# A change to a kernel

A Trainium2 kernel in Tile for eight cores. Each change is traced through the code before it is run; then its result is given, and at the end why.

## The inputs

From the reference program:

~~~python
kernel_name = 'mk_perceiver_d1_seqx_r4_47a45c'
~~~

The reference program's inputs, by name, type and shape, before any split over the cores:

~~~text
x: bfloat16 [16, 64, 256]
ctx_1024: bfloat16 [16, 256, 256]
L0_xattn_Wq: bfloat16 [256, 256]
L0_xattn_bq: bfloat16 [256]
L0_xattn_Wk: bfloat16 [256, 256]
L0_xattn_bk: bfloat16 [256]
L0_xattn_Wv: bfloat16 [256, 256]
L0_xattn_bv: bfloat16 [256]
L0_xattn_Wo: bfloat16 [256, 256]
L0_xattn_bo: bfloat16 [256]
L0_attn_W_qkv: bfloat16 [768, 256]
L0_attn_b_qkv: bfloat16 [768]
L0_attn_W_lat: bfloat16 [16, 16]
L0_attn_b_lat: bfloat16 [16]
L0_attn_W_proj: bfloat16 [256, 256]
L0_attn_b_proj: bfloat16 [256]
L0_ffn_router_w: bfloat16 [256, 8]
L0_ffn_router_b: bfloat16 [8]
L0_ffn_expert_up: bfloat16 [8, 1024, 256]
L0_ffn_expert_down: bfloat16 [8, 256, 1024]
~~~

## The kernel

This version passes the check below.

~~~python
import numpy as np
import ml_dtypes
import concourse.bass as bass
import concourse.tile as tile
from concourse import mybir
BF = mybir.dt.bfloat16
F32 = mybir.dt.float32
ACT = mybir.ActivationFunctionType
ALU = mybir.AluOpType
AX = mybir.AxisListType
NK = 256.0
EPS = 1e-5
NSPIN = 6
NP = 3
MS, MA = 36.57, 0.4286
def input_shard_spec():
    ax = ("core_a", "core_b", "hbm")
    return {"x": (ax, None, None), "ctx_1024": (ax, None, None)}
def _window_counts():
    s, w = 64, 7
    half = w // 2
    cnt = np.zeros((s, s), np.float64)
    for i in range(s):
        a, b = max(0, i - half), min(s, i + half + 1)
        for k in range(a, b):
            cnt[i, k] += 1
        pad = w - (b - a)
        if pad > 0:
            cnt[i, s - 1 if a == 0 else 0] += pad
    return cnt
def _consts():
    bf = ml_dtypes.bfloat16
    p = np.arange(128)
    parts = {}
    parts["ident"] = np.eye(128)
    e = np.zeros((128, 2, 128))
    for c in range(2):
        e[p % 32 == c, c, :] = -1.0
    parts["E"] = e.reshape(128, 256)
    e2 = np.zeros((128, 2, 2, 64))
    for b in range(2):
        for c in range(2):
            e2[p % 32 == 16 * b + 2 * c, b, c, :] = -1.0
    parts["E2"] = e2.reshape(128, 256)
    q = np.arange(64)
    isel = np.zeros((2, 64, 2, 64))
    isel[:, q, :, q] = 1.0
    parts["isel"] = isel.reshape(128, 128)
    cnt = _window_counts()
    lm = np.where(cnt > 0, np.log(np.maximum(cnt, 1)), -30000.0)
    hi = lm.astype(bf).astype(np.float64)
    lo = np.where(cnt > 0, lm - hi, 0.0)
    parts["lm"] = np.tile(np.concatenate([hi, lo], 0), (1, 2))
    parts["bm"] = (p[:, None] // 16 == np.arange(8)[None, :]).astype(np.float64)
    off, cols, o = {}, [], 0
    for k, v in parts.items():
        off[k] = o
        o += v.shape[1]
        cols.append(v)
    off["ident"] = 0
    cb = np.concatenate(cols, 1).astype(np.float32).astype(bf)
    cf = np.zeros((128, 4), np.float32)
    cf[:, 0] = np.where((p // 16) % 2 == 0, 0.25, 0.0)
    cf[:, 1] = np.where((p // 16) % 2 == 1, 0.25, 0.0)
    return cb, off, cf
def kernel(tc, ins, outs):
    nc = tc.nc
    v, a, pe, gp = nc.vector, nc.scalar, nc.tensor, nc.gpsimd
    out = outs[0]
    cb_np, off, cf_np = _consts()
    cb_d = nc.inline_tensor(cb_np, name="cb_const")
    cf_d = nc.inline_tensor(cf_np, name="cf_const")
    with tc.sbuf_pool(name="w", bufs=1) as wp, tc.sbuf_pool(name="t", bufs=2) as tp, \
            tc.psum_pool(name="big", bufs=5) as bigp, tc.psum_pool(name="sm", bufs=2) as smp, \
            tc.psum_pool(name="res", bufs=1) as resp:
        def big(shape, dt=F32):
            return bigp.tile(shape, dt, tag="big", name="big")
        def sm(shape, dt=F32):
            return smp.tile(shape, dt, tag="sm", name="sm")
        x_sb = wp.tile([128, 256], BF, name="x_sb")
        nc.sync.dma_start(out=x_sb[:], in_=ins["x"].rearrange("b s d -> (b s) d"))
        ctxT = wp.tile([128, 2, 512], BF, name="ctxT")
        nc.sync.dma_start_transpose(out=ctxT[:], in_=ins["ctx_1024"].rearrange("b s d -> (b s) d"))
        def loadw(name, key, eng, n=2):
            t = wp.tile([128, n, 256], BF, name=name)
            src = ins[key] if key else ins["ctx_1024"].rearrange("b s d -> (b s) d")
            eng.dma_start(out=t[:], in_=src.rearrange("(c p) d -> p c d", p=128))
            return t
        cb = wp.tile([128, cb_np.shape[1]], BF, name="cb")
        cf = wp.tile([128, 4], F32, name="cf")
        bqr = wp.tile([1, 256], BF, name="bqr")
        nc.scalar.dma_start(out=cb[:, 0:128], in_=cb_d[:, 0:128])
        wq = loadw("wq", "L0_xattn_Wq", nc.scalar)
        wk = loadw("wk", "L0_xattn_Wk", nc.scalar)
        nc.sync.dma_start(out=cf[:], in_=cf_d[:, :])
        nc.sync.dma_start(out=bqr[:], in_=ins["L0_xattn_bq"][:].unsqueeze(0))
        ctxn = loadw("ctxn", None, nc.sync, 4)
        wv = loadw("wv", "L0_xattn_Wv", nc.sync)
        wqkv = loadw("wqkv", "L0_attn_W_qkv", nc.sync, 6)
        nc.sync.dma_start(out=cb[:, 128:], in_=cb_d[:, 128:])
        wo = wp.tile([128, 2, 256], BF, name="wo")
        for r in range(2):
            nc.sync.dma_start(out=wo[:, r, :], in_=ins["L0_xattn_Wo"].rearrange("(x r d) n -> r x d n", r=2, d=16)[r])
        ones = wp.tile([128, 256], BF, name="ones")
        v.memset(ones[:], 1.0)
        rows = wp.tile([128, 10, 256], BF, name="rows")
        v.memset(rows[:], 0.0)
        mhalf = wp.tile([128, 1], F32, name="mhalf")
        v.memset(mhalf[:], -0.5)
        ecst = wp.tile([128, 8], F32, name="ecst")
        v.memset(ecst[:], float(np.e))
        nkc = wp.tile([128, 1], BF, name="nkc")
        v.memset(nkc[:], -1.0 / NK)
        warm = wp.tile([128, 1], F32, name="warm")
        warm2 = wp.tile([128, 1], F32, name="warm2")
        gp.tensor_tensor(out=warm2[:], in0=ecst[:, 0:1], in1=mhalf[:], op=ALU.pow)
        def spin(ps, n):
            w = ps.shape[-1]
            for _ in range(n):
                pe.matmul(ps, lhsT=ones[:, 0:128], rhs=ones[:, 0:w], start=True, stop=True)
        wprojT = wp.tile([128, 2, 256], BF, name="wprojT")
        nc.sync.dma_start_transpose(out=wprojT[:], in_=ins["L0_attn_W_proj"][:, :])
        upT, dnT = [], []
        for e in range(8):
            u = wp.tile([128, 2, 1024], BF, name=f"up{e}")
            nc.sync.dma_start_transpose(out=u[:], in_=ins["L0_ffn_expert_up"][e])
            d = wp.tile([128, 8, 256], BF, name=f"dn{e}")
            nc.sync.dma_start_transpose(out=d[:], in_=ins["L0_ffn_expert_down"][e])
            upT.append(u)
            dnT.append(d)
        ident = cb[:, off["ident"]:off["ident"] + 128]
        E = cb[:, off["E"]:off["E"] + 256].rearrange("p (c k) -> p c k", c=2)
        E2 = cb[:, off["E2"]:off["E2"] + 256].rearrange("p (b c k) -> p b c k", b=2, c=2)
        isel = cb[:, off["isel"]:off["isel"] + 128]
        lm = cb[:, off["lm"]:off["lm"] + 128]
        bm = cb[:, off["bm"]:off["bm"] + 8]
        def layernorm(src, name):
            st = tp.tile([128, 6], F32, tag="st", name="st")
            v.bn_stats(out=st[:], in_=src)
            mv = tp.tile([128, 2], F32, tag="mv", name="mv")
            v.bn_aggr(out=mv[:], in_=st[:])
            ve = tp.tile([128, 1], F32, tag="ve", name="ve")
            v.tensor_scalar(out=ve[:], in0=mv[:, 1:2], scalar1=EPS, scalar2=None, op0=ALU.add)
            rs = tp.tile([128, 1], F32, tag="rs", name="rs")
            gp.tensor_tensor(out=rs[:], in0=ve[:], in1=mhalf[:], op=ALU.pow)
            xh = tp.tile([128, 256], BF, tag="xh", name="xh")
            v.tensor_scalar(out=xh[:], in0=src, scalar1=mv[:, 0:1], scalar2=rs[:], op0=ALU.subtract, op1=ALU.mult)
            ps = sm([128, 2, 128], BF)
            for c in range(2):
                pe.transpose(ps[:, c, :], xh[:, c * 128:(c + 1) * 128], ident)
            xT = wp.tile([128, 2, 128], BF, name=name)
            v.tensor_copy(out=xT[:], in_=ps[:])
            return xT
        order = tc.manual_schedule(engines={mybir.EngineType.PE, mybir.EngineType.Activation, mybir.EngineType.DVE})
        order.__enter__()
        a.activation(warm[:], ones[:, 0:1], ACT.Relu)
        idle = resp.tile([128, 512], F32, tag="res", name="res")
        def wait_warm(n):
            spin(idle[:, 0:256], n)
        wait_warm(14)
        xT1 = layernorm(x_sb[:], "xT1")
        R = {k: i for i, k in enumerate(["bl", "bv", "bo", "aq", "ak", "av", "bp", "kl", "vl", "rb"])}
        gp.dma_start(out=rows[0:1, R["bv"], :], in_=ins["L0_xattn_bv"][:].unsqueeze(0))
        gp.dma_start(out=rows[0:1, R["aq"]:R["aq"] + 3, :], in_=ins["L0_attn_b_qkv"][:].rearrange("(a c d) -> a c d", a=1, c=3))
        gp.dma_start(out=rows[0:1, R["bl"], 0:128].rearrange("p (h d) -> p h d", d=16), in_=ins["L0_attn_b_lat"][:].unsqueeze(0).unsqueeze(0).to_broadcast([1, 8, 16]))
        wl = wp.tile([128, 16], BF, name="wl")
        gp.dma_start(out=wl[:], in_=ins["L0_attn_W_lat"][:, :].unsqueeze(0).to_broadcast([8, 16, 16]))
        for k, key in (("bo", "L0_xattn_bo"), ("bp", "L0_attn_b_proj")):
            gp.dma_start(out=rows[0:1, R[k], :], in_=ins[key][:].unsqueeze(0))
        gp.dma_start(out=rows[0:1, R["rb"], 0:8], in_=ins["L0_ffn_router_b"][:].unsqueeze(0))
        rw = wp.tile([128, 2, 8], BF, name="rw")
        gp.dma_start(out=rw[:], in_=ins["L0_ffn_router_w"].rearrange("(c p) e -> p c e", p=128))
        def row(k):
            return rows[:, R[k], :]
        def q_project(xT, wt, bias, name):
            ps = sm([128, 2, 128])
            for c in range(2):
                for kc in range(2):
                    pe.matmul(ps[:, c, :], lhsT=wt(kc, c), rhs=xT[:, kc, :], start=kc == 0, stop=False)
                pe.matmul(ps[:, c, :], lhsT=bias[:, c * 128:(c + 1) * 128], rhs=ones[0:bias.shape[0], 0:128], start=False, stop=True)
            q = wp.tile([128, 2, 2, 2, 64], BF, name=name)
            src = ps[:].rearrange("p c (b q) -> p c b q", b=2)
            v.tensor_scalar(out=q[:, :, :, 0, :], in0=src, scalar1=cf[:, 0:1], scalar2=None, op0=ALU.mult)
            a.activation(q[:, :, :, 1, :], src, ACT.Copy, scale=cf[:, 1:2])
            return q
        q1 = q_project(xT1, lambda kc, c: wq[:, kc, c * 128:(c + 1) * 128], bqr[:], "q1")
        kps = []
        for c in range(2):
            kps.append(big([128, 512]))
            for kc in range(2):
                pe.matmul(kps[c][:], lhsT=wk[:, kc, c * 128:(c + 1) * 128], rhs=ctxT[:, kc, :], start=kc == 0, stop=kc == 1)
        cs_ps = sm([128, 2, 2])
        for b in range(2):
            for c in range(2):
                for t in range(2):
                    pe.matmul(cs_ps[:, c, b:b + 1], lhsT=ctxn[:, b * 2 + t, c * 128:(c + 1) * 128], rhs=nkc[:], start=t == 0, stop=t == 1)
        csb = tp.tile([128, 2, 2], BF, name="csb")
        v.tensor_copy(out=csb[:], in_=cs_ps[:])
        wait_warm(1)
        mk_ps = sm([128, 2, 2])
        for c in range(2):
            for kc in range(2):
                pe.matmul(mk_ps[:, c, :], lhsT=wk[:, kc, c * 128:(c + 1) * 128], rhs=csb[:, kc, :], start=kc == 0, stop=kc == 1)
        mk = tp.tile([128, 2, 2], F32, name="mk")
        v.tensor_copy(out=mk[:], in_=mk_ps[:])
        kT = wp.tile([128, 2, 512], BF, name="kT")
        a.activation(kT[:, 0, 0:256], kps[0][:, 0:256], ACT.Identity, bias=mk[:, 0, 0:1])
        v.tensor_scalar(out=kT[:, 1, 0:256], in0=kps[1][:, 0:256], scalar1=mk[:, 1, 0:1], scalar2=None, op0=ALU.add)
        a.activation(kT[:, 0, 256:512], kps[0][:, 256:512], ACT.Identity, bias=mk[:, 0, 1:2])
        a.activation(kT[:, 1, 256:512], kps[1][:, 256:512], ACT.Identity, bias=mk[:, 1, 1:2])
        wait_warm(2)
        thl = [wp.tile([128, 4, 32], BF, name=f"thl{b}") for b in range(2)]
        low = [wp.tile([128, 4, 2], F32, name=f"low{b}") for b in range(2)]
        for b in range(2):
            gp.memset(thl[b][:], 0.0)
        def tau(b):
            return thl[b][:, :, 0:2]
        def small(tag):
            return tp.tile([128, 4, 2], F32, tag=tag, name=tag)
        mx = [wp.tile([128, 4, 2], F32, name=f"mx{b}") for b in range(2)]
        def plain_scores(b, g):
            ps = big([128, 2, 256])
            sl = slice(32 * g, 32 * g + 32)
            for c in range(2):
                pe.matmul(ps[:, c, :], lhsT=q1[sl, c, b, :, :], rhs=kT[sl, c, b * 256:(b + 1) * 256], start=True, stop=True,
                          tile_position=(32 * g, 0))
            return ps
        def row_max(b, g, ps):
            v.tensor_reduce(out=mx[b][:, g, :], in_=ps[:], axis=AX.X, op=ALU.max)
        def first_tau(b):
            dn, nu = small("dn"), small("nu")
            yield v.tensor_scalar(out=dn[:], in0=mx[b][:], scalar1=MS, scalar2=4.0, op0=ALU.mult, op1=ALU.add)
            v.scalar_tensor_tensor(out=nu[:], in0=mx[b][:], scalar=1.0 / MS, in1=mx[b][:], op0=ALU.subtract, op1=ALU.mult)
            yield v.reciprocal(out=dn[:], in_=dn[:])
            v.tensor_scalar(out=low[b][:], in0=mx[b][:], scalar1=-1.0, scalar2=-1.0 / NK, op0=ALU.add, op1=ALU.max)
            yield v.scalar_tensor_tensor(out=nu[:], in0=nu[:], scalar=MA * MS, in1=dn[:], op0=ALU.mult, op1=ALU.mult)
            yield v.tensor_tensor(out=tau(b), in0=nu[:], in1=low[b][:], op=ALU.max)
        tauT = [None, None]
        def tau_rows(b):
            ps = resp.tile([128, 128], BF, tag="res", name="res")
            pe.transpose(ps[:], thl[b][:].rearrange("p g r -> p (g r)"), ident)
            return ps
        def spread_rows(b, ps):
            tauT[b] = tp.tile([128, 128], BF, tag=f"tauT{b}", name="tauT")
            v.tensor_copy(out=tauT[b][:], in_=ps[:])
        def spread_tau(b):
            spread_rows(b, tau_rows(b))
        def scores(b):
            pss = [big([128, 2, 2, 128]) for g in range(4)]
            for c in range(2):
                for kc in range(2):
                    k0 = b * 256 + kc * 128
                    for g in range(4):
                        sl = slice(32 * g, 32 * g + 32)
                        pe.matmul(pss[g][:, c, kc, :], lhsT=kT[sl, c, k0:k0 + 128], rhs=q1[sl, c, b, :, :], start=True, stop=False, tile_position=(32 * g, 0))
                    for g in range(4):
                        sl = slice(32 * g, 32 * g + 32)
                        pe.matmul(pss[g][:, c, kc, :], lhsT=E[sl, c, :], rhs=tauT[b][sl, :], start=False, stop=True, tile_position=(32 * g, 0))
            return pss
        def kept(b, g, ps, on_dve=False):
            pt = tp.tile([128, 2, 2, 128], BF, tag=f"pt{b}{g}", name="pt")
            if on_dve:
                v.tensor_scalar(out=pt[:], in0=ps[:], scalar1=0.0, scalar2=None, op0=ALU.max)
            else:
                a.activation(pt[:], ps[:], ACT.Relu)
            return pt
        def support(b, g, pt):
            ct = tp.tile([128, 2, 2, 128], BF, tag=f"ct{b}{g}", name="ct")
            v.tensor_scalar(out=ct[:], in0=pt[:], scalar1=0.0, scalar2=None, op0=ALU.is_gt)
            return ct
        def sums(g, fs, pts):
            for i in range(2):
                for c in range(2):
                    for kc in range(2):
                        pe.matmul(fs[:, i, g, c:c + 1], lhsT=pts[i][:, c, kc, :], rhs=ones[:, 0:1], start=kc == 0, stop=kc == 1)
        def newton(b, fs, p):
            cn, w_, l_, lw = small("cn"), small("w_"), small("l_"), small("lw")
            yield v.reciprocal(out=cn[:], in_=fs[:, 1])
            yield v.scalar_tensor_tensor(out=w_[:], in0=fs[:, 0], scalar=1.0, in1=cn[:], op0=ALU.subtract, op1=ALU.mult)
            yield v.scalar_tensor_tensor(out=w_[:], in0=w_[:], scalar=1.4 if p == 0 else 1.0, in1=tau(b), op0=ALU.mult, op1=ALU.add)
            v.tensor_scalar(out=l_[:], in0=tau(b), scalar1=1.0 / NK, scalar2=None, op0=ALU.add)
            yield v.tensor_tensor(out=tau(b), in0=w_[:], in1=low[b][:], op=ALU.max)
            if p < NP - 2:
                v.scalar_tensor_tensor(out=lw[:], in0=fs[:, 0], scalar=1.0, in1=l_[:], op0=ALU.is_ge, op1=ALU.mult)
                yield v.scalar_tensor_tensor(out=low[b][:], in0=lw[:], scalar=-1.0 / NK, in1=low[b][:], op0=ALU.add, op1=ALU.max)
        v17 = wp.tile([128, 4, 16, 17], BF, name="v17")
        gp.memset(v17[:], 1.0)
        def values(b):
            ps = big([128, 2, 256])
            for t in range(2):
                for kc in range(2):
                    pe.matmul(ps[:, t, :], lhsT=ctxT[:, kc, (b * 2 + t) * 128:(b * 2 + t + 1) * 128], rhs=wv[:, kc, :], start=kc == 0, stop=False)
                pe.matmul(ps[:, t, :], lhsT=ones[:, 0:128], rhs=row("bv"), start=False, stop=True)
            for t in range(2):
                a.copy(out=v17[:, b * 2 + t, :, 0:16], in_=ps[:, t].rearrange("p (h d) -> p h d", d=16))
        wlx = tp.tile([128, 8, 16], BF, name="wlx")
        gp.tensor_tensor(out=wlx[:], in0=wl[:].unsqueeze(1).to_broadcast([128, 8, 16]), in1=bm.unsqueeze(2).to_broadcast([128, 8, 16]), op=ALU.mult)
        bd = wp.tile([128, 128], BF, name="bd")
        wT = wp.tile([128, 2, 768], BF, name="wT")
        def lat_blocks():
            bd_ps = sm([128, 128], BF)
            pe.transpose(bd_ps[:], wlx[:].rearrange("p h j -> p (h j)"), ident)
            a.copy(out=bd[:], in_=bd_ps[:])
        def fold(kc, j0, nj):
            ps = big([128, nj, 128])
            for j in range(nj):
                pe.matmul(ps[:, j, :], lhsT=wqkv[:, j0 + j, kc * 128:(kc + 1) * 128], rhs=ident if j0 + j < 2 else bd[:], start=True, stop=True)
            a.copy(out=wT[:, kc, j0 * 128:(j0 + nj) * 128], in_=ps[:].rearrange("p j d -> p (j d)"))
        def fold_bias():
            col_ps = sm([128, 4])
            for i in range(4):
                src = row("ak" if i < 2 else "av")
                pe.matmul(col_ps[:, i:i + 1], lhsT=src[:, (i % 2) * 128:(i % 2 + 1) * 128], rhs=ones[:, 0:1], start=True, stop=True)
            col = tp.tile([128, 4], BF, name="col")
            a.copy(out=col[:], in_=col_ps[:])
            brow_ps = sm([1, 4, 128])
            for i in range(4):
                pe.matmul(brow_ps[0:1, i, :], lhsT=col[:, i:i + 1], rhs=bd[:], start=True, stop=False)
                pe.matmul(brow_ps[0:1, i, :], lhsT=ones[:, 0:1], rhs=row("bl")[:, 0:128], start=False, stop=True)
            a.copy(out=rows[0:1, R["kl"]:R["kl"] + 2, :].rearrange("p a d -> p (a d)"), in_=brow_ps[:].rearrange("p i d -> p (i d)"))
        ps0 = [plain_scores(0, g) for g in range(3)]
        row_max(0, 0, ps0[0])
        values(0)
        row_max(0, 1, ps0[1])
        ps0.append(plain_scores(0, 3))
        row_max(0, 2, ps0[2])
        ps1 = [plain_scores(1, 0)]
        row_max(0, 3, ps0[3])
        values(1)
        t0 = first_tau(0)
        next(t0)
        row_max(1, 0, ps1[0])
        ps1 += [plain_scores(1, 1), plain_scores(1, 2), plain_scores(1, 3)]
        next(t0)
        lat_blocks()
        row_max(1, 1, ps1[1])
        next(t0)
        next(t0)
        fold(0, 0, 4)
        fold(1, 0, 4)
        wait_warm(3)
        row_max(1, 2, ps1[2])
        spread_tau(0)
        row_max(1, 3, ps1[3])
        t1 = first_tau(1)
        next(t1)
        pss = scores(0)
        for _ in t1:
            pass
        fold(0, 4, 2)
        fold(1, 4, 2)
        fold_bias()
        halves = [(p, b) for p in range(NP) for b in range(2)]
        pv = {}
        def values_of(b, g, pts):
            for i in range(2):
                for c in range(2):
                    for r in range(2):
                        for kc in range(2):
                            pe.matmul(pv[b][64 * r:64 * r + 64, i, c * 4 + g, :], lhsT=pts[i][:, c, kc, 64 * r:64 * r + 64],
                                      rhs=v17[:, b * 2 + kc, 8 * c + 2 * g + r, :], start=kc == 0, stop=kc == 1, tile_position=(0, 64 * r))
        oT = wp.tile([128, 2, 2, 64], BF, name="oT")
        def cross_out(b):
            o = pv[b]
            cn = tp.tile([128, 8], F32, tag="ocn", name="ocn")
            v.reciprocal(out=cn[:], in_=o[:, 1, :, 16])
            d_ = tp.tile([128, 8], F32, tag="od", name="od")
            v.scalar_tensor_tensor(out=d_[:], in0=o[:, 0, :, 16], scalar=1.0, in1=cn[:], op0=ALU.subtract, op1=ALU.mult)
            t_ = tp.tile([128, 8, 16], F32, tag="ot", name="ot")
            v.tensor_tensor(out=t_[:], in0=o[:, 1, :, 0:16], in1=d_[:].unsqueeze(2).to_broadcast([128, 8, 16]), op=ALU.mult)
            o1 = tp.tile([128, 128], BF, tag="o1", name="o1")
            v.tensor_tensor(out=o1[:].rearrange("p (x d) -> p x d", d=16), in0=o[:, 0, :, 0:16], in1=t_[:], op=ALU.subtract)
            ps = resp.tile([128, 128], BF, tag="res", name="res") if b == 0 else sm([128, 128], BF)
            pe.transpose(ps[:], o1[:], ident)
            a.copy(out=oT[:, :, b, :], in_=ps[:].rearrange("p (r q) -> p r q", r=2))
        def steps(gen, n=1):
            for _ in range(n):
                next(gen, None)
        res = None
        if True:
            upd = None
            for i, (p, b) in enumerate(halves):
                last = p == NP - 1
                nxt = halves[i + 1][1] if i + 1 < len(halves) else None
                if last:
                    full = sm([128, 512])
                    pv[b] = full[:, 0:272].rearrange("p (i x d) -> p i x d", i=2, x=8)
                else:
                    full = sm([128, 512])
                    fs = full[:, 0:16].rearrange("p (i g c) -> p i g c", i=2, g=4)
                if nxt is not None:
                    spin(full[:, 272:512], NSPIN)
                add = (lambda g, pts: values_of(b, g, pts)) if last else (lambda g, pts: sums(g, fs, pts))
                pt, ct = [None] * 4, [None] * 4
                up = upd if upd is not None else iter(())
                pt[0] = kept(b, 0, pss[0])
                steps(up, 2)
                ct[0] = support(b, 0, pt[0])
                steps(up, 1)
                pt[1] = kept(b, 1, pss[1])
                ct[1] = support(b, 1, pt[1])
                steps(up, 1)
                add(0, (pt[0], ct[0]))
                pt[2] = kept(b, 2, pss[2])
                old = pss
                if nxt is not None and i > 0:
                    tauT_ps = tau_rows(nxt)
                add(1, (pt[1], ct[1]))
                ct[2] = support(b, 2, pt[2])
                if nxt is not None:
                    if i == 0:
                        tauT_ps = tau_rows(nxt)
                    spread_rows(nxt, tauT_ps)
                    pss = scores(nxt)
                add(2, (pt[2], ct[2]))
                pt[3] = kept(b, 3, old[3], on_dve=nxt is None)
                ct[3] = support(b, 3, pt[3])
                steps(up, 9)
                if nxt is None:
                    cross_out(0)
                    res = resp.tile([128, 256], F32, tag="res", name="res")
                    pe.matmul(res[:], lhsT=ident, rhs=x_sb[:], start=True, stop=False)
                    pe.matmul(res[:], lhsT=ones[:, 0:128], rhs=row("bo"), start=False, stop=False)
                add(3, (pt[3], ct[3]))
                upd = None if last else newton(b, fs, p)
            cross_out(1)
            for r in range(2):
                pe.matmul(res[:], lhsT=oT[:, r].rearrange("p b q -> p (b q)"), rhs=wo[:, r, :], start=False, stop=r == 1)
        order.__exit__(None, None, None)
        ml = wp.tile([128, 4, 32], BF, name="ml")
        gp.memset(ml[:], 0.0)
        nat = []
        for g in range(4):
            ps = big([128, 2, 2, 64])
            pe.matmul(ps[:].rearrange("p b c k -> p (b c) k"), lhsT=isel, rhs=lm[:, 0:64].unsqueeze(1).to_broadcast([128, 4, 64]), start=True, stop=True)
            nat.append(ps)
        xT2 = layernorm(res[:], "xT2")
        q2 = q_project(xT2, lambda kc, c: wT[:, kc, c * 128:(c + 1) * 128], row("aq"), "q2")
        kl_ps = sm([128, 2, 128])
        for c in range(2):
            for kc in range(2):
                pe.matmul(kl_ps[:, c, :], lhsT=wT[:, kc, 256 + c * 128:256 + (c + 1) * 128], rhs=xT2[:, kc, :], start=kc == 0, stop=False)
            pe.matmul(kl_ps[:, c, :], lhsT=row("kl")[:, c * 128:(c + 1) * 128], rhs=ones[:, 0:128], start=False, stop=True)
        klT = wp.tile([128, 2, 128], BF, name="klT")
        v.tensor_copy(out=klT[:], in_=kl_ps[:])
        vl_ps = sm([128, 256])
        for kc in range(2):
            pe.matmul(vl_ps[:], lhsT=xT2[:, kc, :], rhs=wT[:, kc, 512:768], start=kc == 0, stop=False)
        pe.matmul(vl_ps[:], lhsT=ones[:, 0:128], rhs=row("vl"), start=False, stop=True)
        vl = wp.tile([128, 16, 17], BF, name="vl")
        gp.memset(vl[:], 1.0)
        a.copy(out=vl[:, :, 0:16], in_=vl_ps[:].rearrange("p (h d) -> p h d", d=16))
        for g in range(4):
            sl = slice(32 * g, 32 * g + 32)
            ps = nat[g]
            for b in range(2):
                for c in range(2):
                    pe.matmul(ps[:, b, c, :], lhsT=q2[sl, c, b, :, :], rhs=klT[sl, c, b * 64:(b + 1) * 64], start=False, stop=True, tile_position=(32 * g, 0), skip_group_check=True)
            v.tensor_reduce(out=ml[:, g, :].rearrange("p (b r) -> p b r", b=2)[:, :, 0:4].rearrange("p b (c h) -> p b c h", h=2)[:, :, :, 0], in_=ps[:], axis=AX.X, op=ALU.max)
        ml_ps = sm([128, 128], BF)
        pe.transpose(ml_ps[:], ml[:].rearrange("p g r -> p (g r)"), ident)
        mT = tp.tile([128, 128], BF, name="mT")
        v.tensor_copy(out=mT[:], in_=ml_ps[:])
        P2 = wp.tile([128, 4, 2, 128], BF, name="P2")
        tra = []
        for g in range(4):
            ps = big([128, 2, 128])
            pe.matmul(ps[:], lhsT=lm, rhs=isel.unsqueeze(1).to_broadcast([128, 2, 128]), start=True, stop=True)
            tra.append(ps)
        for g in range(4):
            sl = slice(32 * g, 32 * g + 32)
            ps = tra[g]
            for b in range(2):
                pp = slice(64 * b, 64 * b + 64)
                tpos = (32 * g, 64 * b)
                for c in range(2):
                    pe.matmul(ps[pp, c, :], lhsT=klT[sl, c, b * 64:(b + 1) * 64], rhs=q2[sl, c, b, :, :], start=False, stop=False, tile_position=tpos, skip_group_check=True)
                    pe.matmul(ps[pp, c, :], lhsT=E2[sl, b, c, :], rhs=mT[sl, :], start=False, stop=True, tile_position=tpos, skip_group_check=True)
            a.activation(P2[:, g], ps[:], ACT.Exp)
        gl = tp.tile([128, 1], BF, name="gl")
        a.activation(gl[:], P2[:, 3, 1, 127:128], ACT.Gelu)
        o2_ps = sm([128, 16, 17])
        for b in range(2):
            pp = slice(64 * b, 64 * b + 64)
            for h in range(16):
                c, g, r = h // 8, (h % 8) // 2, h % 2
                pe.matmul(o2_ps[pp, h, :], lhsT=P2[pp, g, c, r * 64:(r + 1) * 64], rhs=vl[pp, h, :], start=True, stop=True, tile_position=(64 * b, 64 * b))
        rd = tp.tile([128, 16], F32, name="rd")
        v.reciprocal(out=rd[:], in_=o2_ps[:, :, 16])
        o2 = tp.tile([128, 16, 16], BF, name="o2")
        v.tensor_tensor(out=o2[:], in0=o2_ps[:, :, 0:16], in1=rd[:].unsqueeze(2).to_broadcast([128, 16, 16]), op=ALU.mult)
        o2T_ps = sm([128, 2, 128], BF)
        for c in range(2):
            pe.transpose(o2T_ps[:, c, :], o2[:].rearrange("p h d -> p (h d)")[:, c * 128:(c + 1) * 128], ident)
        o2T = wp.tile([128, 2, 128], BF, name="o2T")
        v.tensor_copy(out=o2T[:], in_=o2T_ps[:])
        pe.matmul(res[:], lhsT=ones[:, 0:128], rhs=row("bp"), start=False, stop=False, skip_group_check=True)
        for c in range(2):
            pe.matmul(res[:], lhsT=o2T[:, c, :], rhs=wprojT[:, c, :], start=False, stop=c == 1, skip_group_check=True)
        xT3 = layernorm(res[:], "xT3")
        acc = wp.tile([128, 256], F32, name="acc")
        a.copy(out=acc[:], in_=res[:])
        lg_ps = sm([128, 8])
        for c in range(2):
            pe.matmul(lg_ps[:], lhsT=xT3[:, c, :], rhs=rw[:, c, :], start=c == 0, stop=False)
        pe.matmul(lg_ps[:], lhsT=ones[:, 0:128], rhs=row("rb")[:, 0:8], start=False, stop=True)
        lg = tp.tile([128, 8], F32, name="lg")
        v.tensor_copy(out=lg[:], in_=lg_ps[:])
        m8 = tp.tile([128, 8], F32, name="m8")
        v.max(out=m8[:], in_=lg[:])
        df = tp.tile([128, 8], F32, name="df")
        v.tensor_scalar(out=df[:], in0=lg[:], scalar1=m8[:, 0:1], scalar2=None, op0=ALU.subtract)
        ex = tp.tile([128, 8], F32, name="ex")
        gp.tensor_tensor(out=ex[:], in0=ecst[:], in1=df[:], op=ALU.pow)
        se = tp.tile([128, 1], F32, name="se")
        v.tensor_reduce(out=se[:], in_=ex[:], axis=AX.X, op=ALU.add)
        v.reciprocal(out=se[:], in_=se[:])
        comb = wp.tile([128, 8], F32, name="comb")
        v.scalar_tensor_tensor(out=comb[:], in0=lg[:], scalar=m8[:, 1:2], in1=ex[:], op0=ALU.is_ge, op1=ALU.mult)
        v.tensor_scalar(out=comb[:], in0=comb[:], scalar1=se[:], scalar2=None, op0=ALU.mult)
        obf = wp.tile([128, 256], BF, name="obf")
        for e in range(8):
            hs = []
            for half in range(2):
                ps = big([128, 4, 128])
                for j in range(4):
                    f0 = (half * 4 + j) * 128
                    for c in range(2):
                        pe.matmul(ps[:, j, :], lhsT=upT[e][:, c, f0:f0 + 128], rhs=xT3[:, c, :], start=c == 0, stop=c == 1)
                h = tp.tile([128, 4, 128], BF, tag=f"h{half}", name="h")
                a.activation(h[:], ps[:], ACT.Gelu)
                hs.append(h)
            y = sm([128, 256])
            for j in range(8):
                pe.matmul(y[:], lhsT=hs[j // 4][:, j % 4, :], rhs=dnT[e][:, j, :], start=j == 0, stop=j == 7)
            v.scalar_tensor_tensor(out=obf[:] if e == 7 else acc[:], in0=y[:], scalar=comb[:, e:e + 1], in1=acc[:], op0=ALU.mult, op1=ALU.add)
        every = wp.tile([128, 8, 256], BF, name="every")
        with tc.collective(replica_groups=[list(range(8))], shared_outs=[every[:]], sems=1) as cc:
            (recv,) = cc.sems
            cc.remote_dma_broadcast_einops(every[:], obf[:], remote_sem=recv, repeat="R p f -> S p R f")
            cc.wait_inc(recv, 16, acquire=[every[:]])
        nc.sync.dma_start(out=out.rearrange("(r b) s d -> (b s) r d", r=8), in_=every[:])
~~~

## The check

Each version is built for the chip and then run in the instruction-level simulator with its race detector on. The run must end, and the outputs must be finite and agree with the reference within bounds. A version can fail by a data race, a semaphore race, a deadlock, NaN or inf, wrong values, a read of memory that it has not written, or a refusal by the build. The simulator fills memory that was never written with NaN and refuses most reads of bytes that still belong to an earlier tile. Tile gives a tile its slot at its first write; tiles of one tag take their slots in the order in which the code first writes them, while other ready work may be reordered; a deadlock over slots is found when the kernel is built.

## Change 1, to the kernel above

~~~diff
--- before.py
+++ after.py
@@ -10,7 +10,6 @@
 AX = mybir.AxisListType
 NK = 256.0
 EPS = 1e-5
-NSPIN = 6
 NP = 3
 MS, MA = 36.57, 0.4286
 def input_shard_spec():
@@ -151,11 +150,11 @@
             xT = wp.tile([128, 2, 128], BF, name=name)
             v.tensor_copy(out=xT[:], in_=ps[:])
             return xT
-        order = tc.manual_schedule(engines={mybir.EngineType.PE, mybir.EngineType.Activation, mybir.EngineType.DVE})
+        order = tc.manual_schedule(engines={mybir.EngineType.PE, mybir.EngineType.Activation, mybir.EngineType.DVE, mybir.EngineType.Pool})
         order.__enter__()
         a.activation(warm[:], ones[:, 0:1], ACT.Relu)
-        idle = resp.tile([128, 512], F32, tag="res", name="res")
         def wait_warm(n):
+            idle = resp.tile([128, 512], F32, tag="res", name="res")
             spin(idle[:, 0:256], n)
         wait_warm(14)
         xT1 = layernorm(x_sb[:], "xT1")
@@ -324,9 +323,11 @@
         row_max(0, 1, ps0[1])
         ps0.append(plain_scores(0, 3))
         row_max(0, 2, ps0[2])
+        wait_warm(4)
         ps1 = [plain_scores(1, 0)]
         row_max(0, 3, ps0[3])
         values(1)
+        wait_warm(3)
         t0 = first_tau(0)
         next(t0)
         row_max(1, 0, ps1[0])
@@ -338,12 +339,13 @@
         next(t0)
         fold(0, 0, 4)
         fold(1, 0, 4)
-        wait_warm(3)
+        wait_warm(4)
         row_max(1, 2, ps1[2])
         spread_tau(0)
         row_max(1, 3, ps1[3])
         t1 = first_tau(1)
         next(t1)
+        wait_warm(2)
         pss = scores(0)
         for _ in t1:
             pass
@@ -389,7 +391,7 @@
                     full = sm([128, 512])
                     fs = full[:, 0:16].rearrange("p (i g c) -> p i g c", i=2, g=4)
                 if nxt is not None:
-                    spin(full[:, 272:512], NSPIN)
+                    spin(full[:, 272:512], 9 if i < 2 else 6)
                 add = (lambda g, pts: values_of(b, g, pts)) if last else (lambda g, pts: sums(g, fs, pts))
                 pt, ct = [None] * 4, [None] * 4
                 up = upd if upd is not None else iter(())
~~~

### Trace

1. The hunks in diff order.
   - `NSPIN = 6` is removed.
   - Pool joins the `tc.manual_schedule` engine set.
   - `idle` moves into `wait_warm`: one "res" tile per call, [128, 512] F32, one PSUM bank.
   - `wait_warm(4)` is added before `ps1`, and `wait_warm(3)` after `values(1)`.
   - `wait_warm(3)` after the folds becomes 4.
   - `wait_warm(2)` is added before `scores(0)`.
   - The loop spin on `full[:, 272:512]` runs 9 times for i<2 and 6 times otherwise.

2. Does a use of `NSPIN` survive? Its only use was `spin(full[:, 272:512], NSPIN)`, now `9 if i < 2 else 6`. `idle` is named only in its own function. No name dangles.

3. Pool order. Can a fixed Pool order close a cycle? Pool's work inside the block, in written order, is: `rs` in `layernorm`, seven DMA starts (`bv`, `aq`, `bl`, `wl`, `bo`, `bp`, `rb`) and the one for `rw`, the two `thl` memsets, the `v17` memset, and `wlx`.
   - `rs` needs `ve` from DVE and `mhalf`, memset before the block. DVE writes `ve` before `xh` asks for `rs`.
   - The row DMAs need `v.memset(rows[:], 0.0)`, which stands before `order.__enter__()`.
   - `wlx` needs `wl`, started earlier on Pool, and `bm`, from a sync DMA started before the block.
   - Every producer is written before its consumer, and PE, Activation and DVE keep the same order, so every data wait points backward and the data waits alone form no cycle.

4. Does anything on Pool rely on program order as a barrier between cores? The Trainium skill's GPSIMD page warns that consecutive Pool instructions do not hold the eight cores together. `wlx` reads `wl`, which a DMA wrote, and each element stays on its own partition. `thl` and `v17` are written by Pool and read on other engines or by later instructions. Tile's waits cover these reads.

5. The "res" slot, bufs=1. First trips: `wait_warm(14)`, (1), (2), (4), (3) and (4) are six tiles, each written only by PE full-array matmuls of 256 columns. Each release depends only on its own matmuls, which lie earlier in PE order. The next tile's first write comes after them.
   Then `spread_tau(0)` takes the slot: PE transposes, DVE copies it to `tauT[0]`.

6. `wait_warm(2)` now follows that copy in the code. Can PE overwrite the bank while DVE reads it? The tile is a new one in the single slot. Its first write waits for the release of the tau tile, which depends on all accessors, `v.tensor_copy(out=tauT[b][:], in_=ps[:])` included. That copy needs only the transpose, written earlier. It precedes `row_max(1, 3, ...)` on DVE, so no DVE wait needs the spin. The bank is handed over in order.

7. After it, i=0 reaches `tau_rows(1)`, a new "res" tile. The previous owner is the idle tile, PE only, so it frees when two matmuls end. Middle trip i=2 has no idle tile left and is as before. In the last trip, `cross_out(0)`'s tile is read by `a.copy`, then `res` takes the slot; no `wait_warm` follows, and no later tile asks for the slot that the long-lived `res` holds.

8. Would a spin break an accumulation? A start flag clears bits over a bank, per the Trainium skill's PSUM page. The idle tile owns its bank alone. In `full`, the spins write columns 272 to 511 before `sums` or `values_of` write columns 0 to 15 or 0 to 271; each of those groups starts its own matmul later. For i=0 the count is 9, for i=2 and i=4 it is 6, always ahead of the groups; i=5 has none. Nothing open is cleared.

9. The "big" pool beside the new spins: five slots. `ps1[0]` is the sixth tile after three `ps0`, one `values`, and `ps0[3]`; it reuses `ps0[0]`, whose `row_max(0, 0, ...)` is already issued. `wait_warm(4)` standing before it allocates only "res". Banks total 5+2+1 = 8.

10. Operands: `idle[:, 0:256]` is 1 KiB of a 2 KiB bank; `ones` is BF [128, 256], memset before the block. Spin width 240 fits. All idle matmuls use the full array, so no row-tile pair shares that bank.

11. Weighing: the riskiest new access is the idle write of `wait_warm(2)` over the tau tile; the release that waits for `spread_rows`' copy closes it. Pool's fixed order follows the data flow. Values are untouched, since idle columns are never read. The forecast is a pass, with the remaining doubt on builder handling of Pool under a manual order.

Verdict before the run: it passes the check (chance of passing: 89 in 100).

### Result

The version passed the check.

## Why change 1 passed

A near version deadlocked:

~~~text
concourse.bass_interp.DeadlockException: Deadlock detected!
Tile res_362 (needed by I-363, InstMatmult from kernel.py::240) is waiting for a slot of tag 'res' (without tag= or offset=, a tile's tag is its name) of pool 'res' (bufs=1); all of that tag's slots are held by res_183.
If the tiles on a line above must be live at the same time, raise bufs= for their tag or give some of them another tag.
Core 0, ins I-365, InstTensorCopy from kernel.py::244 deadlocked waiting for instruction I-363, InstMatmult from kernel.py::240 to complete in instruction I-365
[cut]
~~~

From that version to this one:

~~~diff
--- before.py
+++ after.py
@@ -154,6 +154,6 @@
         order.__enter__()
         a.activation(warm[:], ones[:, 0:1], ACT.Relu)
-        idle = resp.tile([128, 512], F32, tag="res", name="res")
         def wait_warm(n):
+            idle = resp.tile([128, 512], F32, tag="res", name="res")
             spin(idle[:, 0:256], n)
         wait_warm(14)
~~~

The riskiest place is the only slot of tag "res" (`bufs=1`). `spread_tau(0)` needs it for its transpose, and this version puts `wait_warm(2)` after that call. The line that keeps this sound is `idle = resp.tile([128, 512], F32, tag="res", name="res")` inside `wait_warm`. Each call gets its own tile, whose accessors are that call's matmuls alone, so it is released before `tau_rows(0)` writes. The later `wait_warm(2)` takes a new tile, after `v.tensor_copy(out=tauT[b][:], in_=ps[:])` has read the transpose.

In the near version one `idle` served all calls, `wait_warm(2)` included. A slot is released only after every access of its tile. The transpose needed the slot, while `idle`'s last matmuls stood behind that transpose in the manual PE order. The message names the slot, the waiting `res_362` (I-363, InstMatmult) and the holder `res_183`, with I-365, InstTensorCopy, waiting on I-363. Lines 240 and 244 of that version are `pe.transpose` in `tau_rows` and `v.tensor_copy` in `spread_rows`. The first call of `tau_rows` is that of `spread_tau(0)`, and the only "res" tile written before it is `idle`, so `res_183` is `idle` and I-363 that transpose.

The rule comes from the message and from Tile's release rule. In the kernel before the change a shared `idle` was safe, because its last `wait_warm(3)` stood before `spread_tau(0)`.

The trace in hindsight. The forecast was right. Steps 5 and 6 decided it: they give each `wait_warm` call its own tile and hand the slot to `wait_warm(2)` only after the tau copy. They show why the new form works, but not that one shared `idle` would have cycled here.

Step 9 is false in "`ps1[0]` is the sixth tile": the two `kps` tiles also carry tag "big", so it is that tag's eighth. It still falls on the slot of `ps0[0]`, so the conclusion stands.

The doubt in step 11, Pool under a manual order, is settled for the build and the simulator by the pass; the chip is not run.

To carry over. When scratch uses are added under a fixed engine order to a tag with one slot, check whether any use of the scratch tile falls after another tile of that tag is first written: a tile shared by all calls holds the slot until its last access.
